# A change to a kernel

A Trainium2 kernel in raw Bass. Each change is traced through the code before it is run; then its result is given, and at the end why.

## The inputs

The reference program's inputs, by name, type and shape:

~~~text
L0_attn_x: float32 [2, 1024, 128]
L0_attn_Wq: float32 [128, 128]
L0_attn_Wk: float32 [128, 128]
L0_attn_Wv: float32 [128, 128]
L0_attn_Wo: float32 [128, 128]
L0_attn_W_down_kv: float32 [128, 32]
L0_attn_W_up_k: float32 [32, 128]
L0_attn_W_up_v: float32 [32, 128]
L0_ffn_router_w: float32 [160, 128]
L0_ffn_expert_bias: float32 [160]
L0_ffn_w_gate: float32 [160, 64, 128]
L0_ffn_w_down: float32 [160, 128, 64]
L0_ffn_w_gate_shared: float32 [64, 128]
L0_ffn_w_down_shared: float32 [128, 64]
L1_attn_M_init: float32 [128, 128]
L1_attn_eta_w: float32 [128]
L1_attn_eta_b: float32 [1]
L1_attn_alpha_w: float32 [128]
L1_attn_alpha_b: float32 [1]
L1_attn_gate_w: float32 [128]
L1_attn_gate_b: float32 [1]
L1_attn_vg_w1: float32 [128, 128]
L1_attn_vg_w2: float32 [128, 128]
L1_ffn_gate_w: float32 [8, 128]
L1_ffn_w13_weight: float32 [8, 512, 128]
L1_ffn_w2_weight: float32 [8, 128, 256]
~~~

## The kernel

This version passes the check below. Parts that the changes do not touch are left out, as marked.

~~~python
from contextlib import ExitStack
import concourse.bass as bass
import numpy as np
from concourse import mybir
F32 = mybir.dt.float32
BF16 = mybir.dt.bfloat16
F32R = mybir.dt.float32r
I32 = mybir.dt.int32
ALU = mybir.AluOpType
ACT = mybir.ActivationFunctionType
AX = mybir.AxisListType
P = 128
B, S, D = 2, 1024, 128
T = B * S
NT = T // P
G = 4
GW = T // G
TPG = NT // G
H, HD = 16, 8
NH = B * H
QT = S // P
# ... lines 22 to 27 left out
NE, EI, TOPK = 160, 64, 8
MT_N = NE * EI // P
ROUTED = 2.5
CB = 4
ZB = 4
CH = 64
NCH = S // CH
MAX_LR, MIN_DECAY, MAX_NORM, NORM_EPS = 0.2, 0.5, 30.0, 1e-5
# ... lines 36 to 43 left out
class Link:
    def __init__(self, eng, sem):
        self.eng, self.sem, self.n, self.turn = eng, sem, 0, 0
    def sign(self, ins):
        ins.then_inc(self.sem, 1)
        self.n += 1
        return ins
    def wait(self):
        self.eng.wait_ge(self.sem, self.n + self.turn)
# ... lines 53 to 58 left out
def build(nc, a, out):
    with ExitStack() as ctx:
        def sb(name, shape, dt=F32):
            return ctx.enter_context(nc.sbuf_tensor(name, shape, dt))
        def sem(name):
            return ctx.enter_context(nc.semaphore(name))
# ... lines 65 to 69 left out
        bank67 = ctx.enter_context(nc.psum_tensor("bank67", [P, 1024], F32))
        wide = [bank01, bank23, bank45, bank67]
        def bank(n):
            return wide[n // 2][:, (n % 2) * 512:(n % 2) * 512 + 512]
# ... lines 74 to 79 left out
        ident = sb("ident", [P, P])
        half = sb("half", [P, NT])
# ... lines 82 to 84 left out
        wo = sb("wo", [P, D])
# ... lines 86 to 91 left out
        late_f = big[:, 2 * S + 4 * P:3 * S]
# ... lines 93 to 101 left out
        k_stack = [[sb(f"k_stack{s}{u}", [P, S], BF16) for u in range(2)] for s in range(2)]
# ... lines 103 to 122 left out
        evac = [sb(f"evac{u}", [P, GW]) for u in range(2)]
# ... lines 124 to 129 left out
        oT = big[:, 0:T]
# ... lines 131 to 139 stand in the diff
        rest = [ring[:, (2 * g + 1) * S:(2 * g + 1) * S + TPG * NE].rearrange("p (t e) -> p t e", t=TPG) for g in range(G)]
        top = sb("top", [P, NT, 8])
        top_sum = sb("top_sum", [P, NT])
        early_table = sb("early_table", [P, 1])
        top_inv = sb("top_inv", [P, NT])
        cT_first = xn[:, :, :].rearrange("p t d -> p (t d)")
        cT_last = fold[0:NE - P, :, :].rearrange("p a b -> p (a b)")
        cb = [ring[:, u * T:(u + 1) * T] for u in range(CB)]
# ... lines 148 to 161 left out
        def ffn_parts(u, j):
# ... lines 163 to 168 stand in the diff
        accT = big[:, 0:T]
# ... lines 170 to 172 left out
        vg1T = sb("vg1T", [P, D])
# ... lines 174 to 179 stand in the diff
        vg2_cat = sb("vg2_cat", [P, 2 * D])
# ... lines 181 to 188 left out
        steps = sb("steps", [P, NCH, B, 3])
# ... lines 190 to 193 left out
        m_sq = sb("m_sq", [P, B, D])
        m_norm = sb("m_norm", [P, 4, B])
        out_sum = [sb(f"out_sum{b}", [P, CH]) for b in range(B)]
        memT = big[:, 3 * T:4 * T]
        def across(ap, n):
            return bass.AP(ap.tensor, ap.offset, [list(ap.ap[0]), [0, n]])
# ... lines 200 to 216 left out
        earlier = sb("earlier", [P, 4, 4])
# ... lines 218 to 240 left out
        xnT_ready = sem("xnT_ready")
# ... lines 242 to 272 left out
        pv_done = sem("pv_done")
# ... lines 274 to 279 left out
        s_clamped = corner_done
# ... lines 281 to 287 stand in the diff
        oT_psum = sem("oT_psum")
        oT_ready = sem("oT_ready")
        y_psum = sem("y_psum")
        x_ready = sem("x_ready")
# ... lines 292 to 327 left out
        side_ready = sem("side_ready")
        state_ready = [sem(f"state_ready{b}") for b in range(B)]
# ... lines 330 to 333 left out
        scale_ready = sem("scale_ready")
# ... lines 335 to 338 left out
        rows_ready = sem("rows_ready")
        norm_psum = sem("norm_psum")
# ... lines 341 to 344 left out
        shared_psum = sem("shared_psum")
        shared_act = sem("shared_act")
        logit_psum = sem("logit_psum")
        xh_ready = sem("xh_ready")
        bias_ready = sem("bias_ready")
        scaled_ready = sem("scaled_ready")
        gate_ready = sem("gate_ready")
        combine_ready = sem("combine_ready")
# ... lines 353 to 359 stand in the diff
        w_split = sem("w_split")
        hh_ready = sem("hh_ready")
        hl_ready = sem("hl_ready")
        moe_zero = sem("moe_zero")
# ... lines 364 to 367 left out
        hid_ready = sem("hid_ready")
# ... lines 369 to 388 left out
        def _(sp):
            for g in range(G):
                ts = slice(g * TPG, (g + 1) * TPG)
# ... lines 392 to 396 left out
                             (b_router[:], bass.AP(a["b_router"].tensor, 0, [[0, P], [1, NE]]))):
# ... lines 398 to 492 left out
            def load_rows(m, u, h):
                sp.dma_start(cb[u][:, h * S:(h + 1) * S], bass.AP(c_dram.tensor, m * (2 * T) + h * S, [[0, EI], [T, 2], [1, S]]))\
                    .then_inc((cb_early, cb_loaded)[h][u], 16)
            def load_rows2(e, u):
                for h in range(2):
                    sp.dma_start(cb[u][:, h * S:(h + 1) * S], bass.AP(c2_dram.tensor, e * T + h * S, [[0, P], [1, S]]))\
                        .then_inc(cb_loaded[2 * u + h], 16)
            sp.wait_ge(w_saved[0], 16 + NH // 2 * 16)
            sp.wait_ge(w_saved[1], 16 + NH // 2 * 32)
            for u in range(CB):
# ... lines 503 to 516 stand in the diff
                    load_rows(u, u, h)
            with sp.Fori(0, MT_N // CB - 1) as i:
# ... lines 519 to 539 left out
            for g in range(G):
                ts = slice(g * TPG, (g + 1) * TPG)
                sp.wait_ge(x_ready, G * 3 + g + 1)
                sp.dma_start(x_dram(out)[:, ts, :], x[:, ts, :]).then_inc(stored, 16)
            sp.wait_ge(stored, 16 * G)
        @block.gpsimd
        def _(pool):
            link = Link(pool, pool_link)
            link(pool.memset(ident[:], 0.0))
            pool.affine_select(out=ident[:], in_=ident[:], compare_op=ALU.not_equal, fill=1.0, base=0,
                               pattern=[[-1, P]], channel_multiplier=1).then_inc(consts, 1)
            pool.iota(time, [[1, S]], base=-(S // 2), channel_multiplier=0).then_inc(table, 1)
            pool.iota(diagonal, [[1, P]], base=0, channel_multiplier=-1).then_inc(table, 1)
# ... lines 553 to 558 stand in the diff
                link.sign(pool.memset(v_cur[u][:, :, HD:HD + 1], 1.0))
            link(pool.memset(head_ones[:], 1.0))
# ... lines 561 to 565 left out
            def norm(k):
                for g in range(G):
                    ts = slice(g * TPG, (g + 1) * TPG)
                    pool.wait_ge(var_ready, G * k + g + 1)
                    link(pool.tensor_scalar(rstd[:, ts], mv[:, ts, 1], EPS, None, ALU.add))
                    pool.tensor_tensor(rstd[:, ts], rstd[:, ts], half[:, ts], ALU.pow).then_inc(rstd_ready, 1)
            norm(0)
            def late_part(k):
                g, s_ = 2 + k // 4, k % 4
                part, cols = late_parts[k], slice(g % 2 * GW, (g % 2 + 1) * GW)
# ... lines 576 to 631 left out
            def fast_products(i, u):
                pool.wait_ge(pv_done, i * (2 * QT) + ((u + 1) * QT + RING))
# ... lines 634 to 653 left out
            for u in range(2):
# ... lines 655 to 669 stand in the diff
            pool.sem_inc(moe_zero, 1)
            link(pool.memset(earlier[:], 0.0))
            for i in range(4):
                if i < 3:
                    link.sign(pool.memset(earlier[:, i, i + 1:4], 1.0))
                link.sign(pool.memset(needed[:, i:i + 1], 2.0 - i))
            for e in range(NE2):
                link.sign(pool.memset(order8[:, e:e + 1], float(NE2 - e)))
            link.wait()
# ... lines 679 to 682 left out
            link.wait()
# ... lines 684 to 694 left out
            for h in range(2):
                ts = slice(h * NT // 2, (h + 1) * NT // 2)
# ... lines 697 to 704 left out
            for g in range(G):
                cols = slice(g * GW, (g + 1) * GW)
# ... lines 707 to 709 left out
        def _(act):
# ... lines 711 to 718 left out
            def norm(k, follow):
                for g in range(G):
                    n = G * k + g
                    act.wait_ge(xnT_psum, n + 1)
                    cols = slice(g * GW, (g + 1) * GW)
                    act.activation(xnT[:, cols], bank(n % 2), ACT.Copy).then_inc(xnT_ready, 1)
                    if g:
                        follow(g - 1)
            def high_x(g, k=3):
                cols = slice(g * GW, (g + 1) * GW)
# ... lines 729 to 800 left out
            with act.Else():
# ... lines 802 to 807 left out
                act.sem_inc(prT_ready, CREDIT)
                with act.Fori(0, NH // 2) as i:
                    for c in range(2 * QT + 1):
# ... lines 811 to 817 left out
                        if c >= 1:
# ... lines 819 to 821 left out
                            act.activation(prT[(c - 1) % 2], wide[2][:], ACT.Copy).then_inc(prT_ready, 1)
            for g in range(G):
                act.wait_ge(oT_psum, g + 1)
                act.activation(oT[:, g * GW:(g + 1) * GW], bank(g % 2), ACT.Copy).then_inc(oT_ready, 1)
            act.activation(early_table[:], half[:, 0:1], ACT.Sigmoid)
            def take_logits(g):
                act.wait_ge(logit_psum, g + 1)
# ... lines 829 to 858 stand in the diff
                ready(act, weighted, n - 1)
                act.wait_ge(done, n + CREDIT)
                act.activation(hh[(c - 1) % 2][:], hidden, ACT.Copy).then_inc(split, 1)
            with act.Fori(0, MT_N // 2) as i:
                for c in range(2 * G):
                    n = i * (2 * G) + c
                    ready(act, z_psum, n)
                    act.activation(bank(4 + c % ZB), bank(4 + c % ZB), ACT.Silu).then_inc(silu_ready, 1)
                    high_part(n, c, bank(4 + (c - 1) % ZB), hid_ready, down_done, hh_ready)
            high_part(MT_N * G, 0, bank(4 + ZB - 1), hid_ready, down_done, hh_ready)
            for g in range(G):
                act.wait_ge(acc_done, 1)
                act.activation(accT[:, g * GW:(g + 1) * GW], bank(g), ACT.Copy).then_inc(accT_ready, 1)
            act.wait_ge(fold_psum, 1)
            link(act.activation(vg2_cat[:, 0:D], vg2T[:], ACT.Copy, scale=1.0 / CH))
            act.activation(vg2_cat[:, D:2 * D], bank(2)[:, 0:D], ACT.Copy, scale=1.0 / CH).then_inc(fold_ready, 1)
            for b in range(B):
                act.activation(state[b][:, D:2 * D], bank(2)[:, D:2 * D], ACT.Copy).then_inc(fold_ready, 1)
# ... lines 877 to 879 left out
            act.activation(half_rows, bank(4)[0:2 * B * NCH, 0:D], ACT.Copy).then_inc(km_ready, 1)
            act.wait_ge(gate_psum, 1)
            act.activation(by_chunk[:, 0, :], bank(4)[:, 0:B * NCH], ACT.Sigmoid, bias=b_tok[:, 2:3]).then_inc(gate_row, 1)
            act.wait_ge(steps_ready, 1)
            for b in range(B):
                act.activation(kept[b], state[b][:], ACT.Copy, scale=steps[:, 0, b, 0:1]).then_inc(side_ready, 1)
            for n in range(NCH):
                act.wait_ge(scale_ready, n + 1)
# ... lines 888 to 891 left out
                if n < NCH - 1:
                    act.wait_ge(state_ready[0], n + 1)
                    act.activation(m_sq[:, 0, :], state[0][:, 0:D], ACT.Square, accum_out=m_norm[:, 0, 0:1]).then_inc(side_ready, 1)
                for b in range(B):
# ... lines 896 to 902 stand in the diff
            act.activation(exp8, soft[:], ACT.Exp).then_inc(exp2_ready, 1)
            high_x(G - 1)
            act.sem_inc(silu2_ready, CREDIT)
            for g in range(G):
                ready(act, gate_z, g)
                act.activation(gated[g], bank(2 * (g % 2)), ACT.Silu).then_inc(silu2_ready, 1)
                ready(act, up_z, g)
                act.activation(first_up[g], bank(2 * (g % 2) + 1), ACT.Copy).then_inc(first_taken, 1)
            for c in range(2):
                ready(act, gate_z, G + c)
                act.activation(act_out[c], bank(4 + 2 * c), ACT.Silu).then_inc(silu2_ready, 1)
            for g in range(G):
                act.wait_ge(c2T_psum, g + 1)
                ins = act.activation(cb[0][:, g * GW:(g + 1) * GW], bank(g), ACT.Copy)
                if g % 2:
                    ins.then_inc(cb_loaded[g // 2], 16)
            act.sem_inc(hh2_ready, CREDIT)
            def take_c2T(h):
                act.wait_ge(c2T_psum, G + h + 1)
                act.activation(c2T[:, h * S:(h + 1) * S], wide[h][0:NE2, :], ACT.Copy).then_inc(c2T_ready, 1)
# ... lines 923 to 947 left out
        def _(pe):
            pe.wait_ge(consts, 1)
            def norm(k, read_group=None, spares=0):
                for g in range(G):
                    n = G * k + g
                    if g >= 2:
                        pe.wait_ge(xnT_ready, n - 1)
                    for _ in range(spares if g else 0):
                        pe.matmul(bank(n % 2), hh[0][:, 0:P], hh[0][:], start=True, stop=True)
                    pe.wait_ge(xn_ready, n + 1)
                    for t in range(TPG):
                        ins = pe.transpose(bank(n % 2)[:, t * P:(t + 1) * P], xn[:, g * TPG + t, :], ident[:])
                    ins.then_inc(xnT_psum, 1)
                    if read_group and g:
                        read_group(g - 1)
                if read_group:
                    read_group(G - 1)
            def spare(n, count):
                for _ in range(count):
                    pe.matmul(bank(n), xh[:, 0:P], xh[:, 0:GW], start=True, stop=True)
# ... lines 968 to 981 left out
            def products_of(g):
                cols = xnT[:, g * GW:(g + 1) * GW]
# ... lines 984 to 989 left out
                pe.matmul(bank(2 + g % 2), wq[:], cols, start=True, stop=True).then_inc(q_psum, 1)
                pe.matmul(bank(4 + g % 2), a_up[:, 0:D], cols, start=True, stop=True).then_inc(k_psum, 1)
# ... lines 992 to 1007 left out
            pe.matmul(bank(6)[0:1, 0:G], ones[:, 0:1], qk_sums[:], start=True, stop=True).then_inc(bound_psum, 1)
            pe.wait_ge(bound_part, 1)
# ... lines 1010 to 1015 stand in the diff
                    pe.wait_ge(oT_ready, g - 1)
                for t in range(TPG):
                    ins = pe.transpose(bank(g % 2)[:, t * P:(t + 1) * P],
                                       o_heads[:, q0 + t, 1 + b * H:1 + (b + 1) * H, :].rearrange("p n d -> p (n d)"), ident[:])
# ... lines 1020 to 1023 left out
            with pe.If(fast == 1):
                pe.sem_inc(first_half, CREDIT)
                pe.sem_inc(whole, CREDIT)
                pe.sem_inc(pv_done, RING)
# ... lines 1028 to 1080 left out
                body(NH // 2 - 1, 0, True)
                turn_heads(0)
# ... lines 1083 to 1088 stand in the diff
                pe.sem_inc(o_psum, CREDIT)
                with pe.Fori(0, NH // 2) as i:
                    for c in range(2 * QT + 2):
# ... lines 1092 to 1107 left out
                        if c >= 2:
# ... lines 1109 to 1111 left out
                            ready(pe, prT_ready, n)
                            free(pe, o_ready, n)
                            for k in range(QT):
                                ins = pe.matmul(bank(6 + c % 2)[:, 0:HD], prT[c % 2][:, k * P:(k + 1) * P],
                                                v_cur[u][:, k, 0:HD], start=(k == 0), stop=(k == QT - 1))
# ... lines 1117 to 1132 stand in the diff
            projection(2)
            projection(3)
# ... lines 1135 to 1139 left out
            def router_logits(g):
                pe.wait_ge(xnT_ready, G + g + 1)
                for t in range(TPG):
                    ins = pe.matmul(logits1(g)[:, t // 2, t % 2 * NE:(t % 2 + 1) * NE], xnT[:, (g * TPG + t) * P:(g * TPG + t + 1) * P],
                                    w_router[:], start=False, stop=True, skip_group_check=True)
                ins.then_inc(logit_psum, 1)
                if g < G - 2:
                    pe.wait_ge(gate_ready, g + 1)
                    router_biases(g + 2)
            pe.wait_ge(bias_ready, 1)
# ... lines 1150 to 1181 stand in the diff
            def three(out_, w, x_, stop, start=True):
                for k, (i, j) in enumerate(((0, 0), (1, 0), (0, 1))):
                    ins = pe.matmul(out_, w[i], x_[j], start=start and k == 0, stop=stop and k == 2,
                                    skip_group_check=not start)
# ... lines 1186 to 1189 left out
            def down_high(done_step, w, n, ready_high, opens=False):
                ready(pe, ready_high, n)
                for k, part in enumerate(w):
                    ins = pe.matmul(bank(done_step % G), part, hh[done_step % 2][:], start=opens and k == 0, stop=False,
                                    skip_group_check=True)
# ... lines 1195 to 1199 left out
            with pe.Fori(0, MT_N // CB) as i:
                for c in range(turn_):
                    n, u, g = i * turn_ + c, c // G, c % G
# ... lines 1203 to 1215 stand in the diff
                for t in range(TPG):
                    ins = pe.transpose(bank(4 + g)[:, t * P:(t + 1) * P], accT[:, g * GW + t * P:g * GW + (t + 1) * P], ident[:])
# ... lines 1218 to 1221 left out
            def half_sums(h):
# ... lines 1223 to 1226 left out
                    ins = pe.matmul(bank(4)[0:2 * B * NCH, 0:D], by_half[:, t, :], xn[:, t, :], start=(t == 0), stop=(t == NT - 1))
# ... lines 1228 to 1234 stand in the diff
                pe.matmul(bank(2 + g % 2)[0:2, :], w_tok[:, 0:2], xnT[:, g * GW:(g + 1) * GW], start=True, stop=True).then_inc(tok_psum, 1)
            spare(1, 14)
            norm(2, token_scalars)
# ... lines 1238 to 1244 left out
            pe.transpose(bank(5)[:, 0:2 * C2], half_rows, ident[0:2 * C2, 0:2 * C2]).then_inc(km_psum, 1)
            spare(7, 2)
            pe.wait_ge(km_ready, 2)
            pe.matmul(bank(4)[:, 0:B * NCH], across(w_tok[:, 2:3], P), k_mean[:], start=True, stop=True).then_inc(gate_psum, 1)
            spare(7, 6)
            pe.wait_ge(steps_ready, 1)
            pe.wait_ge(fold_ready, 1 + B)
            for n in range(NCH):
# ... lines 1253 to 1265 stand in the diff
                    if n:
                        pe.wait_ge(out_taken[b], n)
                    pe.matmul(bank(4 + b)[:, 0:CH], state[b][:, 0:D], chunk[b], start=True, stop=True)
                spare(7, 2)
# ... lines 1270 to 1283 left out
            def router_logits2(g):
                pe.wait_ge(xnT_ready, 3 * G + g + 1)
# ... lines 1286 to 1295 left out
            for g in range(G):
                cols = slice(g * GW, (g + 1) * GW)
# ... lines 1298 to 1304 left out
            for c in range(2):
                cols = slice(c * GW, (c + 1) * GW)
# ... lines 1307 to 1323 left out
            def ffn_step(i, c, last):
# ... lines 1325 to 1328 left out
                cols = slice(g * GW, (g + 1) * GW)
# ... lines 1330 to 1338 left out
                if ahead:
                    free(pe, gated_ready, n + G)
                    three(bank(5 + 2 * (c % 2)), ffn_parts(u, 1), (xh[:, cols], xl[:, cols]), True).then_inc(up_z, 1)
# ... lines 1342 to 1355 left out
            for g in range(G):
                pe.wait_ge(accT2_ready, g + 1)
                for t in range(TPG):
                    ins = pe.transpose(bank(4 + g)[:, t * P:(t + 1) * P], accT[:, g * GW + t * P:g * GW + (t + 1) * P], ident[:])
                ins.then_inc(acc2_psum, 1)
# ... lines 1361 to 1370 stand in the diff
                            dve.wait_ge(x_ready, G * (k - 1) + g + 1)
                        for t in tiles:
                            link.sign(dve.bn_stats(stats[:, t, :], x[:, t, :]))
                        link.wait()
                        for t in tiles:
                            ins = dve.bn_aggr(mv[:, t, :], stats[:, t, :])
                            if t < tiles[-1]:
                                link.sign(ins)
                        link.wait()
                        ins.then_inc(var_ready, 1)
                    if g >= 1:
                        tiles = range((g - 1) * TPG, g * TPG)
                        dve.wait_ge(rstd_ready, G * k + g)
                        for t in tiles:
                            ins = dve.tensor_scalar(xn[:, t, :], x[:, t, :], mv[:, t, 0:1], rstd[:, t:t + 1], ALU.subtract, ALU.mult)
                            if t < tiles[-1]:
                                link.sign(ins)
                        link.wait()
                        ins.then_inc(xn_ready, 1)
            def low_x(k, g):
                cols = slice(g * GW, (g + 1) * GW)
# ... lines 1392 to 1456 left out
            with dve.If(fast == 1):
# ... lines 1458 to 1472 left out
                def finish(n, u, part):
# ... lines 1474 to 1481 left out
                    else:
                        flink.wait()
                        for h in range(2):
                            inv = o_inv[:, u, h:QT:2]
# ... lines 1486 to 1515 left out
            with dve.Else():
# ... lines 1517 to 1521 left out
                with dve.Fori(0, NH // 2) as i:
                    per_turn = 2 * QT * 4
                    slink.turn = i * per_turn
                    for c in range(2 * QT + 2):
# ... lines 1526 to 1536 left out
                        if c >= 2:
                            n, u, q = i * (2 * QT) + (c - 2), (c - 2) // QT, (c - 2) % QT
                            ready(dve, exp_ready, n)
                            slink(dve.reciprocal(row[:, c % 2, 3:4], row[:, c % 2, 2:3]))
                            ready(dve, o_psum, n)
                            o_tile = o_heads[:, q, :, :].rearrange("p n d -> p (n d)")
                            dve.tensor_scalar(o_tile[:, bass.ds((i * 2 + (u + 1)) * HD, HD)], bank(6 + c % 2)[:, 0:HD],
                                              row[:, c % 2, 3:4], None, ALU.mult).then_inc(o_ready, 1)
# ... lines 1545 to 1556 stand in the diff
                dve.wait_ge(gate_ready, g + 1)
                for t in tiles:
                    link.sign(dve.max(top[:, t, :], gates[:, t, :]))
                link.wait()
                left = rest[g]
                for t in tiles:
                    link.sign(dve.match_replace(left[:, t % TPG, :], top[:, t, :], gates[:, t, :], -1.0))
                link(dve.tensor_reduce(top_sum[:, ts], top[:, ts, :], AX.X, ALU.add))
# ... lines 1565 to 1577 stand in the diff
                ready(dve, high_ready, n - 1)
                dve.wait_ge(done, n + (1 + CREDIT))
                dve.tensor_tensor(hl[(c - 1) % 2][:], hidden, hh[(c - 1) % 2][:].bitcast(F32), ALU.subtract).then_inc(split, 1)
            with dve.Fori(0, MT_N // CB) as i:
                for c in range(CB * G):
                    n, u, g = i * (CB * G) + c, c // G, c % G
                    if g % 2 == 0:
                        dve.wait_ge((cb_early, cb_loaded)[g // 2][u], i * 16 + 16)
                    ready(dve, silu_ready, n)
# ... lines 1587 to 1598 stand in the diff
                if h == 0:
                    dve.wait_ge(halves_zero, 1)
                for half_ in range(2):
                    ins = dve.tensor_scalar(half_column(half_, 0, ts.start, ts.stop), inv_norm[half_ * CH:(half_ + 1) * CH, ts],
# ... lines 1603 to 1605 left out
                link.wait()
                ins.then_inc(by_half_ready, 1)
            def chunk_sums(g):
                dve.wait_ge(tok_ready, g + 1)
                dve.tensor_reduce(tok_sum[:, g * GW // CH:(g + 1) * GW // CH],
                                  tok_rows[:, g * GW:(g + 1) * GW].rearrange("p (c t) -> p c t", t=CH), AX.X, ALU.add).then_inc(tok_sums, 1)
# ... lines 1612 to 1632 left out
            def take_out(n):
                for b in range(B):
                    dve.wait_ge(side_ready, B + 5 * n + (2 if n < NCH - 1 else 1) + b)
                    dve.scalar_tensor_tensor(memT[:, b * S + n * CH:b * S + (n + 1) * CH], bank(4 + b)[:, 0:CH], m_norm[:, 3, b:b + 1],
                                             out_sum[b][:], ALU.mult, ALU.add).then_inc(out_taken[b], 1)
            for n in range(NCH):
                dve.wait_ge(norm_psum, n + 1)
                dve.tensor_copy(m_norm[:, 1, :], bank(6)[:, 256:256 + B]).then_inc(norm_sq, 1)
                if n:
                    take_out(n - 1)
                for b in range(B):
                    dve.wait_ge(old_psum[b], n + 1)
                    dve.wait_ge(side_ready, 5 * n + b + 1)
                    link.sign(dve.scalar_tensor_tensor(kept[b], bank(2 + b)[:, 0:2 * D], steps[:, n, b, 1:2], kept[b], ALU.mult, ALU.add))
                    if b == 0:
                        dve.wait_ge(norm_ready, n + 1)
# ... lines 1649 to 1658 stand in the diff
                    for b in range(B):
                        link.sign(dve.tensor_scalar(kept[b], kept[b], m_norm[:, 3, b:b + 1], None, ALU.mult))
# ... lines 1661 to 1671 stand in the diff
                dve.wait_ge(mem_psum, g + 1)
                dve.tensor_tensor(x[:, ts, :], x[:, ts, :], bank(g).rearrange("p (t d) -> p t d", t=TPG), ALU.add)\
                    .then_inc(x_ready, 1)
            norm(3)
# ... lines 1676 to 1680 left out
            dve.tensor_tensor(soft[:], logits, by_row(r_max[:], NE2), ALU.subtract).then_inc(shifted, 1)
# ... lines 1682 to 1741 left out
            for g in range(G):
                ts = slice(g * TPG, (g + 1) * TPG)
# ... lines 1744 to 1772 left out
~~~

## The check

Each version is built for the chip and then run in the instruction-level simulator with its race detector on. The run must end, and the outputs must be finite and agree with the reference within bounds. A version can fail by a data race, a semaphore race, a deadlock, NaN or inf, wrong values, a read of memory that it has not written, or a refusal by the build. The simulator fills memory that was never written with NaN and refuses most reads of bytes that still belong to an earlier tile.

## Change 1, to the kernel above

~~~diff
--- before.py
+++ after.py
@@ -131,9 +131,10 @@
         w_router = sb("w_router", [P, NE])
         b_router = sb("b_router", [P, NE])
         b_part = [sb(f"b_part{u}", [P, NE], F32R) for u in range(3)]
-        b_rest = sb("b_rest", [P, NE])
+        b_rest = late_f[:, 0:NE]
         bias_rows = sb("bias_rows", [P, NE], F32R)
         ones_r = sb("ones_r", [P, P], F32R)
+        pair_rows = sb("pair_rows", [P, P])
         w_shared = sb("w_shared", [P, EI])
         wd_shared = sb("wd_shared", [EI, D])
         gates = big[:, 2 * T:2 * T + NT * NE].rearrange("p (t e) -> p t e", t=NT)
@@ -163,6 +164,7 @@
             return [w_parts[:, u * 6 * D + (3 * k + j) * D:u * 6 * D + (3 * k + j + 1) * D] for k in range(2)]
         act_out = [q_stack[0][u][:].bitcast(F32) for u in range(2)]
         shared_hid = act_out + [k_stack[0][u][:].bitcast(F32) for u in range(2)]
+        shared_z = [k_stack[1][u][:].bitcast(F32) for u in range(2)] + [evac[u][:] for u in range(2)]
         hid = [q_stack[1][u][:].bitcast(F32) for u in range(2)]
         hh = [sb(f"hh{u}", [P, GW], F32R) for u in range(2)]
         hl = [sb(f"hl{u}", [P, GW], F32R) for u in range(2)]
@@ -174,6 +176,7 @@
         vg2 = sb("vg2", [P, D])
         vg2T = sb("vg2T", [P, D])
         ones = sb("ones", [P, P])
+        norm_unit = sb("norm_unit", [P, 1])
         root = sb("root", [P, NT])
         state = [sb(f"state{b}", [P, 2 * D]) for b in range(B)]
         kept = [ring[:, 7 * S + b * 2 * D:7 * S + (b + 1) * 2 * D] for b in range(B)]
@@ -281,7 +284,7 @@
         max_ready = evac_ready
         exp_ready = exp_done
         prT_psum = evacT_psum
-        prT_ready = sem("prT_ready")
+        prT_ready = pv_done
         o_psum = first_half
         o_ready = head_ready
         o_all = sem("o_all")
@@ -353,7 +356,8 @@
         xl_ready = sem("xl_ready")
         cT_psum = sem("cT_psum")
         cT_ready = sem("cT_ready")
-        cT_end = sem("cT_end")
+        spread_psum = sem("spread_psum")
+        shared_ready = sem("shared_ready")
         c_saved = sem("c_saved")
         cb_early = [sem(f"cb_early{u}") for u in range(CB)]
         cb_loaded = [sem(f"cb_loaded{u}") for u in range(CB)]
@@ -503,14 +507,13 @@
                 load_pair(u, u)
             for g in range(G):
                 cols = slice(g * GW, (g + 1) * GW)
-                sp.wait_ge(cT_ready, min(2 * g + 2, 2 * G - 1))
-                if g == G - 1:
-                    sp.wait_ge(cT_end, 1)
+                sp.wait_ge(cT_ready, 2 * g + 1)
                 sp.dma_start(c_dram[0:P, cols], cT_first[:, cols]).then_inc(c_saved, 16)
+                sp.wait_ge(cT_ready, 2 * g + 2)
                 sp.dma_start(c_dram[P:NE, cols], cT_last[:, cols]).then_inc(c_saved, 16)
                 if g % 2:
                     sp.wait_ge(c_saved, 2 * (g + 1) * 16)
-                    for u in range(2):
+                    for u in range(g // 2, 2):
                         load_rows(u, u, g // 2)
             for u in range(2, CB):
                 for h in range(2):
@@ -553,6 +556,7 @@
             link(pool.memset(half[:], -0.5))
             link(pool.memset(root[:], 0.5))
             link(pool.memset(ones[:], 1.0))
+            link(pool.memset(norm_unit[:], 1.0 / (MAX_NORM * MAX_NORM)))
             link(pool.memset(m_norm[:], 0.0))
             for u in range(2):
                 link(pool.memset(v_cur[u][:], 0.0))
@@ -655,15 +659,18 @@
                 split_chunk(NH // 2 - 1, u)
             pool.wait_ge(w1_loaded, 4 * 16)
             link(pool.tensor_copy(ones_r[:], ones[:]))
+            for e in range(2):
+                link.sign(pool.tensor_copy(pair_rows[:, e:P:2], across(ident[:, e:e + 1], EI)))
+            link.wait()
             link(pool.tensor_copy(b_part[0][:], b_router[:]))
-            link(pool.tensor_tensor(b_rest[:], b_router[:], b_part[0][:].bitcast(F32), ALU.subtract))
-            link(pool.tensor_copy(b_part[1][:], b_rest[:]))
-            link(pool.tensor_tensor(b_rest[:], b_rest[:], b_part[1][:].bitcast(F32), ALU.subtract))
-            link(pool.tensor_copy(b_part[2][:], b_rest[:]))
+            link(pool.tensor_tensor(b_rest, b_router[:], b_part[0][:].bitcast(F32), ALU.subtract))
+            link(pool.tensor_copy(b_part[1][:], b_rest))
+            link(pool.tensor_tensor(b_rest, b_rest, b_part[1][:].bitcast(F32), ALU.subtract))
+            link(pool.tensor_copy(b_part[2][:], b_rest))
             for u in range(3):
                 link(pool.tensor_scalar(b_part[u][:], b_part[u][:].bitcast(F32), ident[:, u:u + 1], None, ALU.mult))
-            link(pool.tensor_tensor(b_rest[:], b_part[0][:].bitcast(F32), b_part[1][:].bitcast(F32), ALU.add))
-            pool.tensor_tensor(bias_rows[:], b_rest[:], b_part[2][:].bitcast(F32), ALU.add).then_inc(bias_ready, 1)
+            link(pool.tensor_tensor(b_rest, b_part[0][:].bitcast(F32), b_part[1][:].bitcast(F32), ALU.add))
+            pool.tensor_tensor(bias_rows[:], b_rest, b_part[2][:].bitcast(F32), ALU.add).then_inc(bias_ready, 1)
             pool.wait_ge(o_all, 1)
             link.sign(pool.memset(hid[0], 0.0))
             link(pool.memset(hid[1], 0.0))
@@ -829,30 +836,40 @@
                 act.activation(gates[:, g * TPG:(g + 1) * TPG, :].rearrange("p (b t) e -> p b t e", b=2),
                                logits1(g).rearrange("p b (t e) -> p b t e", t=2), ACT.Sigmoid).then_inc(gate_ready, 1)
             def take_group(g):
+                act.wait_ge(shared_psum, g + 1)
+                act.activation(shared_z[g][0:EI], bank(2 + g % 2)[0:EI, :], ACT.Copy)
+                act.activation(shared_hid[g][0:EI], bank(2 + g % 2)[0:EI, :], ACT.Sigmoid).then_inc(shared_act, 1)
                 take_logits(g)
                 high_x(g, 1)
-            def take_shared(g):
-                act.wait_ge(shared_psum, g + 1)
-                act.activation(shared_hid[g][0:EI], bank(2 + g % 2)[0:EI, :], ACT.Silu).then_inc(shared_act, 1)
             act.wait_ge(w_saved[0], 16 + NH // 2 * 16)
+            act.wait_ge(moe_zero, 1)
             norm(1, take_group)
             take_group(G - 1)
-            act.wait_ge(moe_zero, 1)
             def take_cT(g):
                 cols = slice(g * GW, (g + 1) * GW)
                 act.wait_ge(cT_psum, g + 1)
                 act.activation(cT_first[:, cols], bank(4 + g % 2), ACT.Copy).then_inc(cT_ready, 1)
-                if g < G - 1:
-                    act.activation(cT_last[:, cols], bank(6 + g % 2)[0:NE - P, :], ACT.Copy).then_inc(cT_ready, 1)
-            for g in range(G):
-                if g < 2:
-                    take_shared(2 * g)
-                    take_shared(2 * g + 1)
+                act.activation(cT_last[:, cols], bank(6 + g % 2)[0:NE - P, :], ACT.Copy).then_inc(cT_ready, 1)
+            def take_spread(k):
+                act.wait_ge(spread_psum, k + 1)
+                ins = act.activation(cb[0][:, (2 + k) * GW:(3 + k) * GW], bank(6 + k), ACT.Copy)
+                if k:
+                    ins.then_inc(cb_loaded[0], 16)
+            def scale_chosen(g):
                 act.wait_ge(combine_ready, g + 1)
                 for t in range(TPG):
                     act.activation(rest[g][:, t, :], rest[g][:, t, :], ACT.Copy, scale=top_inv[:, g * TPG + t:g * TPG + t + 1])\
                         .then_inc(scaled_ready, 1)
-                take_cT(g)
+            scale_chosen(0)
+            scale_chosen(1)
+            act.activation(early_table[:], half[:, 0:1], ACT.Silu)
+            take_cT(0)
+            scale_chosen(2)
+            take_cT(1)
+            take_cT(2)
+            take_cT(3)
+            take_spread(0)
+            take_spread(1)
             act.sem_inc(silu_ready, CREDIT)
             act.sem_inc(hh_ready, CREDIT - 1)
             def high_part(n, c, hidden, weighted, done, split):
@@ -896,7 +913,7 @@
                     act.wait_ge(out_psum[b], n + 1)
                     act.activation(out_sum[b][:], bank(4 + b)[:, CH:2 * CH], ACT.Copy).then_inc(side_ready, 1)
                 for b in range(B if n < NCH - 1 else 0):
-                    act.wait_ge(state_ready[b], n + 1)
+                    act.wait_ge(state_ready[b], (b + 1) * (n + 1))
                     act.activation(kept[b], state[b][:], ACT.Copy, scale=steps[:, n + 1, b, 0:1]).then_inc(side_ready, 1)
             norm(3, high_x)
             act.wait_ge(shifted, 1)
@@ -1010,6 +1027,14 @@
             pe.transpose(bank(5)[0:1, 0:H], bound[0:H, 4:5], ident[0:H, 0:H]).then_inc(bound_psum, 1)
             pe.wait_ge(bound_root, 1)
             pe.matmul(bank(6)[:, 0:1], ones[0:1, :], bound[0:1, 1:2], start=True, stop=True).then_inc(bound_psum, 1)
+            def projection(g):
+                pe.wait_ge(oT_ready, g + 1)
+                if g >= 2:
+                    pe.wait_ge(x_ready, g - 1)
+                for t in range(TPG):
+                    ins = pe.matmul(bank(2 + g % 2)[:, t * P:(t + 1) * P], oT[:, g * GW + t * P:g * GW + (t + 1) * P], wo[:],
+                                    start=True, stop=True)
+                ins.then_inc(y_psum, 1)
             def turn_heads(g):
                 b, q0 = g // 2, (g % 2) * TPG
                 if g >= 2:
@@ -1083,6 +1108,8 @@
                 turn_heads(1)
                 for half_ in range(2):
                     turn(NH, 0, half_)
+                projection(0)
+                projection(1)
             with pe.Else():
                 pe.sem_inc(s_psum, CREDIT)
                 pe.sem_inc(prT_psum, CREDIT)
@@ -1117,16 +1144,8 @@
                             ins.then_inc(o_psum, 1)
                 turn_heads(0)
                 turn_heads(1)
-            def projection(g):
-                pe.wait_ge(oT_ready, g + 1)
-                if g >= 2:
-                    pe.wait_ge(x_ready, g - 1)
-                for t in range(TPG):
-                    ins = pe.matmul(bank(2 + g % 2)[:, t * P:(t + 1) * P], oT[:, g * GW + t * P:g * GW + (t + 1) * P], wo[:],
-                                    start=True, stop=True)
-                ins.then_inc(y_psum, 1)
-            projection(0)
-            projection(1)
+                projection(0)
+                projection(1)
             pe.wait_ge(o_all, 1)
             turn_heads(2)
             turn_heads(3)
@@ -1150,32 +1169,45 @@
             for g in range(2):
                 router_biases(g)
             def shared_hidden(g):
+                pe.wait_ge(x_ready, min(g + 3, G))
                 if g >= 2:
                     pe.wait_ge(shared_act, g - 1)
                 pe.matmul(bank(2 + g % 2)[0:EI, :], w_shared[:], xnT[:, g * GW:(g + 1) * GW], start=True, stop=True)\
                     .then_inc(shared_psum, 1)
-            norm(1, router_logits, 4)
-            pe.wait_ge(x_ready, G)
-            for g in range(G):
-                if g < 2:
-                    shared_hidden(2 * g)
-                    shared_hidden(2 * g + 1)
-                if g == 0:
-                    pe.wait_ge(gate_ready, G)
-                if g == 2:
-                    pe.wait_ge(shared_act, G)
-                    for k in range(G):
-                        pe.matmul(bank(k), wd_shared[:], shared_hid[k][0:EI], start=True, stop=False, skip_group_check=True)
+            def tokens_of(g):
+                pe.wait_ge(xnT_ready, G + g + 1)
+                shared_hidden(g)
+                router_logits(g)
+            norm(1, tokens_of)
+            def clear_sums(times):
+                for g in range(times * G):
+                    pe.matmul(bank(g % G), hh[0][:, 0:P], hh[1][:], start=True, stop=False, skip_group_check=True)
+            pe.wait_ge(shared_act, G)
+            clear_sums(4)
+            pe.wait_ge(gate_ready, G)
+            def shared_sum(g):
+                pe.wait_ge(shared_ready, g + 1)
+                return pe.matmul(bank(g), wd_shared[:], shared_hid[g][0:EI], start=False, stop=False, skip_group_check=True)
+            for g in range(G):
                 if g >= 2:
                     pe.wait_ge(cT_ready, 2 * (g - 1))
                 for t in range(TPG):
-                    pe.wait_ge(scaled_ready, g * TPG + t + 1)
+                    if g < G - 1:
+                        pe.wait_ge(scaled_ready, g * TPG + t + 1)
+                    elif t == 0:
+                        pe.wait_ge(combine_ready, G)
                     pe.transpose(bank(4 + g % 2)[:, t * P:(t + 1) * P], rest[g][:, t, 0:P], ident[:])
                     ins = pe.transpose(bank(6 + g % 2)[0:NE - P, t * P:(t + 1) * P], rest[g][:, t, P:NE], ident[:])
                 ins.then_inc(cT_psum, 1)
+                if g < 2:
+                    clear_sums(1)
+                if g == 1:
+                    shared_sum(0)
+            for k in range(2):
+                pe.wait_ge(cT_ready, 2 * (3 + k))
+                pe.matmul(bank(6 + k), pair_rows[:], cT_first[:, (2 + k) * GW:(3 + k) * GW], start=True, stop=True).then_inc(spread_psum, 1)
             pe.wait_ge(moe_zero, 1)
-            pe.wait_ge(cT_ready, 2 * G - 1)
-            pe.wait_ge(cT_end, 1)
+            pe.wait_ge(cT_ready, 2 * G)
             pe.wait_ge(xl_ready, G)
             for opened in (z_psum, down_done, low_used):
                 pe.sem_inc(opened, CREDIT)
@@ -1203,13 +1235,18 @@
                     cols = slice(g * GW, (g + 1) * GW)
                     if g == 0:
                         pe.wait_ge(parts_loaded[u], i * 32 + 32)
+                    if c == 2:
+                        pe.wait_ge(cb_loaded[0], 16)
                     pe.wait_ge(hl_ready, n + (CREDIT + 3 - ZB))
                     three(bank(4 + c % ZB), up_parts(u), (xh[:, cols], xl[:, cols]), True).then_inc(z_psum, 1)
                     down_low((c - 3) % turn_, down((c - 3) % turn_), n - 3, hl_ready, CREDIT + 1).then_inc(low_used, 1)
                     down_high((c - 2) % turn_, down((c - 2) % turn_), n - 2, hh_ready).then_inc(down_done, 1)
             for c in range(2):
                 down_low(turn_ - 3 + c, down(turn_ - 3 + c), MT_N * G - 3 + c, hl_ready, CREDIT + 1).then_inc(low_used, 1)
+                if c == 0:
+                    shared_sum(1)
                 down_high(turn_ - 2 + c, down(turn_ - 2 + c), MT_N * G - 2 + c, hh_ready).then_inc(down_done, 1)
+                shared_sum(2 + c)
             down_low(turn_ - 1, down(turn_ - 1), MT_N * G - 1, hl_ready, CREDIT + 1).then_inc(acc_done, 1)
             for g in range(G):
                 pe.wait_ge(accT_ready, g + 1)
@@ -1228,7 +1265,7 @@
                 return ins
             def token_scalars(g):
                 if g < G - 1:
-                    spare(7, 2)
+                    spare(4, 2)
                 pe.wait_ge(xnT_ready, 2 * G + g + 1)
                 if g >= 2:
                     pe.wait_ge(tok_ready, g - 1)
@@ -1253,13 +1290,13 @@
                 chunk = [xnT[:, b * S + n * CH:b * S + (n + 1) * CH] for b in range(B)]
                 for b in range(B):
                     if n:
-                        pe.wait_ge(state_ready[b], n)
+                        pe.wait_ge(state_ready[b], (b + 1) * n)
                     pe.matmul(bank(b)[:, 0:CH], state[b][:, D:2 * D], chunk[b], start=True, stop=True).then_inc(mz_psum[b], 1)
-                if n:
-                    pe.wait_ge(rows_ready, n)
-                    pe.wait_ge(side_ready, B + 5 * (n - 1) + 1)
-                pe.matmul(bank(6)[:, 256:256 + B], ones[:], m_norm[:, 0, :], start=True, stop=True).then_inc(norm_psum, 1)
-                for b in range(B):
+                    if b == 0:
+                        if n:
+                            pe.wait_ge(rows_ready, n)
+                            pe.wait_ge(side_ready, B + 5 * (n - 1) + 1)
+                        pe.matmul(bank(6)[:, 256:256 + B], across(norm_unit[:], P), m_norm[:, 0, :], start=True, stop=True).then_inc(norm_psum, 1)
                     pe.matmul(bank(2 + b)[:, 0:2 * D], across(steps[:, n, b, 2:3], P), state[b][:],
                               start=True, stop=True).then_inc(old_psum[b], 1)
                 for b in range(B):
@@ -1361,10 +1398,12 @@
         @block.vector
         def _(dve):
             link = Link(dve, dve_link)
-            def norm(k):
+            def norm(k, make_x=None):
                 for g in range(G + 1):
                     if g < G:
                         tiles = range(g * TPG, (g + 1) * TPG)
+                        if make_x:
+                            make_x(g)
                         if k == 0:
                             dve.wait_ge(x_loaded, 16 * G)
                         else:
@@ -1545,12 +1584,16 @@
                     assert slink.n == per_turn
                 ready(dve, o_ready, NH * QT - 1)
                 dve.sem_inc(o_all, 1)
-            for g in range(G):
+            def add_projection(g):
                 ts = slice(g * TPG, (g + 1) * TPG)
                 dve.wait_ge(y_psum, g + 1)
                 dve.tensor_tensor(x[:, ts, :], x[:, ts, :], bank(2 + g % 2).rearrange("p (t d) -> p t d", t=TPG), ALU.add)\
                     .then_inc(x_ready, 1)
-            norm(1)
+            norm(1, add_projection)
+            def shared_product(g):
+                dve.wait_ge(shared_act, g + 1)
+                dve.tensor_tensor(shared_hid[g][0:EI], shared_hid[g][0:EI], shared_z[g][0:EI], ALU.mult).then_inc(shared_ready, 1)
+            shared_product(0)
             for g in range(G):
                 tiles = range(g * TPG, (g + 1) * TPG)
                 ts = slice(g * TPG, (g + 1) * TPG)
@@ -1565,13 +1608,18 @@
                 link(dve.tensor_scalar(top_sum[:, ts], top_sum[:, ts], 1e-9, -1.0 / ROUTED, ALU.add, ALU.mult))
                 link.sign(dve.reciprocal(top_inv[:, ts], top_sum[:, ts]))
                 link.wait()
-                dve.scalar_tensor_tensor(left[:, :, :], left[:, :, :], 0.0, gates[:, ts, :], ALU.max, ALU.subtract).then_inc(combine_ready, 1)
+                ins = dve.scalar_tensor_tensor(left[:, :, :], left[:, :, :], 0.0, gates[:, ts, :], ALU.max, ALU.subtract)
+                if g == G - 1:
+                    link(ins)
+                    inv = top_inv[:, ts]
+                    ins = dve.tensor_tensor(left[:, :, :], left[:, :, :],
+                                            bass.AP(inv.tensor, inv.offset, [list(inv.ap[0]), list(inv.ap[1]), [0, NE]]), ALU.mult)
+                ins.then_inc(combine_ready, 1)
             for g in range(G):
                 low_x(1, g)
-            dve.wait_ge(cT_psum, G)
-            dve.tensor_copy(cT_last[:, (G - 1) * GW:G * GW], bank(6 + (G - 1) % 2)[0:NE - P, :]).then_inc(cT_end, 1)
-            dve.wait_ge(cT_end, 1)
-            dve.wait_ge(cT_ready, 2 * G - 1)
+            for g in range(1, G):
+                shared_product(g)
+            dve.wait_ge(cb_loaded[0], 16)
             dve.memset(bank(4 + ZB - 1), 0.0).then_inc(hid_ready, CREDIT)
             dve.sem_inc(hl_ready, CREDIT + 1)
             def low_part(n, c, hidden, high_ready, done, split):
@@ -1587,12 +1635,12 @@
                     dve.tensor_tensor(bank(4 + c % ZB), bank(4 + c % ZB), cb[u][:, g * GW:(g + 1) * GW], ALU.mult).then_inc(hid_ready, 1)
                     low_part(n, c, bank(4 + (c - 1) % ZB), hh_ready, low_used, hl_ready)
             low_part(MT_N * G, 0, bank(4 + ZB - 1), hh_ready, low_used, hl_ready)
-            for g in range(G):
+            def add_experts(g):
                 ts = slice(g * TPG, (g + 1) * TPG)
                 dve.wait_ge(acc_psum, g + 1)
                 dve.tensor_tensor(x[:, ts, :], x[:, ts, :], bank(4 + g).rearrange("p (t d) -> p t d", t=TPG), ALU.add)\
                     .then_inc(x_ready, 1)
-            norm(2)
+            norm(2, add_experts)
             def inverse_norms(h):
                 ts = slice(h * NT // 2, (h + 1) * NT // 2)
                 dve.wait_ge(root_ready, h + 1)
@@ -1649,10 +1697,8 @@
                         if n:
                             dve.wait_ge(out_taken[0], n)
                             dve.wait_ge(out_taken[1], n)
-                        link(dve.tensor_scalar(m_norm[:, 3, :], m_norm[:, 2, :], 1e-6, None, ALU.add))
-                        link(dve.reciprocal(m_norm[:, 3, :], m_norm[:, 3, :]))
-                        dve.tensor_scalar(m_norm[:, 3, :], m_norm[:, 3, :], MAX_NORM, 1.0, ALU.mult, ALU.min)\
-                            .then_inc(scale_ready, 1)
+                        link(dve.tensor_scalar(m_norm[:, 3, :], m_norm[:, 2, :], 1e-6 / MAX_NORM, 1.0, ALU.add, ALU.max))
+                        dve.reciprocal(m_norm[:, 3, :], m_norm[:, 3, :]).then_inc(scale_ready, 1)
                 link.wait()
                 dve.wait_ge(scale_ready, n + 1)
                 if n < NCH - 1:
@@ -1661,11 +1707,13 @@
                     link.wait()
                     for b in range(B):
                         dve.wait_ge(err_psum[b], n + 1)
-                        dve.scalar_tensor_tensor(state[b][:], bank(6 + b)[:, 0:2 * D], steps[:, n, b, 1:2],
-                                                 kept[b], ALU.mult, ALU.add).then_inc(state_ready[b], 1)
-                    dve.wait_ge(state_ready[1], n + 1)
-                    dve.tensor_tensor_reduce(m_sq[:, 1, :], state[1][:, 0:D], state[1][:, 0:D], 1.0, 0.0,
-                                             ALU.mult, ALU.add, m_norm[:, 0, 1:2]).then_inc(rows_ready, 1)
+                        for cols in (slice(0, 2 * D),) if b == 0 else (slice(0, D), slice(D, 2 * D)):
+                            dve.scalar_tensor_tensor(state[b][:, cols], bank(6 + b)[:, cols], steps[:, n, b, 1:2],
+                                                     kept[b][:, cols], ALU.mult, ALU.add).then_inc(state_ready[b], 1)
+                            if b and cols.start == 0:
+                                dve.wait_ge(state_ready[1], 2 * n + 1)
+                                dve.tensor_tensor_reduce(m_sq[:, 1, :], state[1][:, 0:D], state[1][:, 0:D], 1.0, 0.0,
+                                                         ALU.mult, ALU.add, m_norm[:, 0, 1:2]).then_inc(rows_ready, 1)
             take_out(NCH - 1)
             for g in range(G):
                 ts = slice(g * TPG, (g + 1) * TPG)
~~~

### Trace

1. Hunks in order.
- `b_rest` becomes `late_f[:, 0:NE]`. `pair_rows`, `norm_unit` and `shared_z` (over `k_stack[1]` and `evac`) are new.
- `prT_ready` aliases `pv_done`. `cT_end` goes; `spread_psum` and `shared_ready` come.
- SP waits `cT_ready` at 2g+1 and 2g+2, and no longer loads half 1 of `cb[0]` before its loop.
- Pool fills `norm_unit` and `pair_rows`.
- ACT: Sigmoid plus a copy replaces Silu, `moe_zero` is waited earlier, and the take order changes, with `take_spread`.
- ACT, PE and DVE: `state_ready[1]` counts two per chunk.
- PE: `projection(0)` and `projection(1)` move into both branches. `tokens_of`, `clear_sums`, `shared_sum`, the spread matmuls, `spare(4, 2)` and the memory-loop order also change.
- DVE: additions move inside `norm`; `shared_product`, group 3 scaling, the new norm formula and a split state write come in.

2. Space and names. SBUF loses 640 bytes per partition and gains 512+4. Semaphores lose two and gain two. `late_f` spans `big` columns 2560 to 3071, so 160 columns fit. `oT` ends at 2048 and `gates` begins at 4096, so neither overlaps. The earlier users of `late_f` are in left-out lines; this remains unseen.

3. Slow path: ACT opens `prT_ready` with CREDIT in its Else, and PE's `sem_inc(pv_done, RING)` stands under `fast == 1`. Only one branch runs, so the printed increments do not mix.

4. Projections in branches: does PE wait for an ACT copy that cannot come? `projection(0)` waits `oT_ready` 1, given by ACT after its own branch. `turn_heads(0)` and `(1)` are issued first, and the two calls already preceded `wait_ge(o_all, 1)`. Both branches increment `y_psum` twice. Closed.

5. DVE `norm(1, add_projection)`. Group 0: `y_psum` 1, `x_ready` 1, stats. Group 1: `x_ready` 2, then `rstd_ready` for group 0 from Pool. Group 2 gives `x_ready` 3 and group 3 gives 4. PE `projection(2)` and `(3)` need `x_ready` 1 and 2. `shared_hidden(0)` writes bank 2 after `x_ready` 3, so projections 0 and 2 are consumed; `shared_hidden(1)` writes bank 3 after 4. Neither DVE step waits on PE's transposes, so no cycle is printed.

6. PE and ACT in norm 1. PE: transposes 0, transposes 1, `tokens_of(0)`. ACT copies groups 0 and 1, then `take_group(0)` waits `shared_psum` 1, which PE issues after `xnT_ready` G+1. `router_logits(0)` waits `gate_ready` 1, given in that `take_group(0)`. In the middle trip, `tokens_of(1)` waits `gate_ready` 2; ACT needs `xnT_psum` for group 2, issued before `tokens_of(1)`. `shared_hidden(2)` needs `shared_act` 1. Closed.

7. The copy into `shared_z[g]` has no increment. The next Sigmoid carries `shared_act`, and the Trainium skill on PSUM says the ScalarE queue is strict FIFO; DVE waits g+1 before reading. z times sigmoid(z) is silu. Both DVE inputs start at partition 0. The `moe_zero` wait follows `o_all`, so attention's use of these stacks is over on the printed lines.

8. `clear_sums` writes banks 0 to 3. Are they free? Banks 0 and 1: `tokens_of(3)` waited `xnT_ready` 2G. Banks 2 and 3: `wait_ge(shared_act, G)`. It multiplies `hh[0]` by `hh[1]`. The old spares read `hh[0]` here, and `down_high` for n = -2 needs it zero. The first write of `hh[1]` is not in a printed line. An unwritten `hh[1]` would be a read of unwritten memory; the fill of `hh` is left out, so this stays a risk. ACT's later write of `hh[1]` follows `take_spread(1)`, whose matmul follows the clears; matmuls complete in program order, as the skill's TensorE page states.

9. Sums. All clears precede `shared_sum(0)`, which waits `shared_ready` 1. The clear sets the bits in each bank, so later `start=False` writes add. After the loop, `shared_sum(1)` lands after `down_low(turn_ - 3)`, and sums 2 and 3 precede the last `down_low` that raises `acc_done`. Bank 1's last writer has stop=False, which has no effect by the PSUM page. `shared_hid` must now outlive the loop; no printed loop line writes `q_stack[0]` or `k_stack[0]`.

10. cT chain. ACT gives `scaled_ready` 8, then PE group 0 raises `cT_psum` 1. ACT `take_cT(0)` gives 2, `scale_chosen(2)` gives `scaled_ready` 12, `take_cT(1)` gives `cT_ready` 4. PE group 2 needs `cT_ready` 2 and scaled 9 to 12. Group 3 needs `cT_ready` 4 and `combine_ready` 4, and DVE reaches that without ACT's scaling. DVE links the first result before multiplying by `top_inv`, itself waited. The broadcast shape is [P, 4, 160]. Closed.

11. Spread. k=0 writes bank 6 after `cT_ready` 6, so `take_cT(2)` has read it; k=1 writes bank 7 after 8. Column m of `pair_rows` selects row m%2. The old DMA dims `[0, EI], [T, 2]` also put row p%2 on partition p. `bias_ready` follows `pair_rows` on Pool, and PE waits it. `cb[0]` half 1 covers `rest[0]`, whose transposes are finished. SP loads half 0 of u=0,1 at g=1 and half 1 of u=1 at g=3.

12. Loop entry. DVE waits `cb_loaded[0]` 16 before clearing bank 7, and PE's first z waits `hl_ready`, raised after that. At c=2 PE also waits `cb_loaded[0]` 16 before bank 6. On trips i=1 to the last the value is already at least 16. The ACT increment is the only one that can meet the first wait, since reloads follow use of the slot in the unseen SP loop.

13. `norm(2, add_experts)`: DVE reads bank 4+g later now. `spare(4, 2)` first runs after `xn_ready` 2G+2, by when `add_experts(0)` is done. `spare(7, 2)` comes after all of norm 2. Closed; the old `spare(7, 2)` inside would have met bank 7's reader, and it was moved.

14. Memory loop. `state_ready[1]` is 2n+1 after the first half and 2n+2 after the second. ACT waits (b+1)(n+1), PE (b+1)n: n=1 gives 2, n=15 gives 30. Square sums read the first half after 2n+1. PE's norm matmul writes bank 6 after `state_ready[0]` n, so DVE has left bank 6; bank 7 is touched only after `state_ready[1]` 2n. `side_ready` stays at five per chunk.

15. Norm formula. 1/900 in the matmul makes the root norm/30; 1/max(norm/30 + 1e-6/30, 1) equals min(30/(norm+1e-6), 1). `norm_unit` is filled by Pool in its opening block. The in-place reciprocal follows `link(...)`.

16. No printed line leads to a failure. The riskiest new accesses are `hh[1]` in `clear_sums` and the write to `late_f` before `o_all`; their earlier writers are left out. Of the visible ones, the riskiest is PE's bank 6 and 7 reuse, closed by `pe.wait_ge(cT_ready, 2 * (3 + k))` and `dve.wait_ge(cb_loaded[0], 16)`. The forecast is a pass, with a stale or unwritten read, or a race on reused SBUF, as the remaining risk.

Verdict before the run: it passes the check (chance of passing: 77 in 100).

### Result

The version passed the check. It also gave the right result on a Trainium2 chip.

## Why change 1 passed

A near version failed with a data race:

~~~text
PsumBankConflict: PSUM bank conflict (core 0): DVE WRITE(bank67) and the earlier PE WRITE(bank67) both use PSUM bank 7, partitions 0-31, and nothing orders them: the earlier instruction is PE instruction #1538 and engine DVE is only synchronized with PE instructions through #1536.
Prior Instruction I-4175 :  PE Matmult wait:S[cT_ready]>=8 out=[dt.float32@bank67_set+512:[[1024, 128], [1, 512]]] in=[dt.float32@xn_set+1536:[[2048, 128], [1, 512]], dt.float32@pair_rows_set:[[128, 128], [1, 128]]] start_tensor_calc=True stop_tensor_calc=True tile_size=(128, 128) tile_position=(0, 0)  update:S[spread_psum]++1
[cut]
~~~

From that version to this one:

~~~diff
--- before.py
+++ after.py
@@ -1620,5 +1620,5 @@
             for g in range(1, G):
                 shared_product(g)
-            dve.wait_ge(cT_ready, 2 * G)
+            dve.wait_ge(cb_loaded[0], 16)
             dve.memset(bank(4 + ZB - 1), 0.0).then_inc(hid_ready, CREDIT)
             dve.sem_inc(hl_ready, CREDIT + 1)
~~~

The weakest place is bank 7 just before the expert loop. `take_cT(3)` reads it, then the new matmul for `k == 1` writes it, ACT's `take_spread(1)` reads it, and DVE clears it through `dve.memset(bank(4 + ZB - 1), 0.0)`. The PSUM page decides the case: two engines may not use one bank and quadrant at the same time, so that use must be ordered.

`dve.wait_ge(cb_loaded[0], 16)` does this. ACT waits `spread_psum` 2, copies `bank(6 + k)` into `cb[0]`, and only then adds 16. SP no longer issues the first half-1 load of `cb[0]`, so no other printed increment can meet this first wait.

The near version had `dve.wait_ge(cT_ready, 2 * G)`, a wait for 8. The matmul itself waits for 8, so one value released both the PE write and the DVE write. The message names them: Matmult I-4175 with `wait:S[cT_ready]>=8` writing `bank67`, PE #1538, while DVE is synchronized only through #1536. ACT's read of the bank would also have been unordered with the memset; the message does not name that pair. PE's bank 6 reuse has its own `pe.wait_ge(cb_loaded[0], 16)` at `c == 2`.

The trace in hindsight. The forecast was right. Steps 11 and 12 decided it: the spread chain through banks 6 and 7, then DVE's wait on `cb_loaded[0]` before its clear. Step 16 also named that wait as closing the riskiest visible reuse. Two points rested on left-out lines: who first fills `hh[1]` before `clear_sums` (step 8) and who used `late_f` before Pool writes `b_rest` (step 2). The simulator pass shows no unwritten read and no unordered access there; the chip's right result fits this without proving the ordering.

To carry over. When a new matmul and copy are put into a PSUM bank between its old last reader and another engine's clear, check that the clear waits on the new last reader, not on the semaphore value that also releases the new matmul.
